# A change to a kernel

A Trainium2 kernel in raw Bass. Each change is traced through the code before it is run; then its result is given, and at the end why.

## The inputs

The reference program's inputs, by name, type and shape:

~~~text
x: float32 [128, 128, 512]
adj: float32 [128, 128]
L0_gnn_Wq: float32 [512, 512]
L0_gnn_bq: float32 [512]
L0_gnn_Wk: float32 [512, 512]
L0_gnn_bk: float32 [512]
L0_gnn_Wv: float32 [512, 512]
L0_gnn_bv: float32 [512]
L0_gnn_Wo: float32 [512, 512]
L0_gnn_bo: float32 [512]
L1_gnn_Wq: float32 [512, 512]
L1_gnn_bq: float32 [512]
L1_gnn_Wk: float32 [512, 512]
L1_gnn_bk: float32 [512]
L1_gnn_Wv: float32 [512, 512]
L1_gnn_bv: float32 [512]
~~~

## The kernel

This version passes the check below. Parts that the changes do not touch are left out, as marked.

~~~python
from contextlib import ExitStack
import concourse.bass as bass
from concourse import mybir
F32 = mybir.dt.float32
F32R = mybir.dt.float32r
ALU = mybir.AluOpType
ACT = mybir.ActivationFunctionType
P = 128
NODES = 128
D = 512
H = 8
HD = D // H
HB = 4
HALVES = H // HB
NC = D // P
GB = 2
T = GB * NODES
SCALE = 1.0 / 8.0
EPS = 1e-5
SQ = 32
BLK = P // SQ
MASKED = -1000000000.0
BIG = 3.0e38
WEIGHTS = ["q0", "k0", "v0", "o0", "q1", "k1", "v1"]
N_STAGE = 6
DVE_W = 2
FIRST_W = 6
assert HD * 2 == P and NC * 2 == H and HB == NC
def adj_resnorm_kernel(nc, x_tok, x_feat, adj, wts, biases, out):
    G = x_feat.shape[0]
    def live(group):
        return not isinstance(group, int) or 0 <= group < G
    with ExitStack() as ctx:
        def sb(name, shape, dt=F32):
            return ctx.enter_context(nc.sbuf_tensor(name, shape, dt))
        def ps(name, shape):
            return ctx.enter_context(nc.psum_tensor(name, shape, F32))
        def sem(name):
            return ctx.enter_context(nc.semaphore(name))
# ... lines 40 to 50 left out
        x1_res = sb("x1_res", [P, GB, D])
        prob = [sb(f"prob{b}", [P, HALVES, HB, NODES]) for b in range(GB)]
        blocks_t = sb("blocks_t", [P, BLK, HALVES, HB, SQ])
        prob_t = [sb(f"prob_t{b}", [P, BLK, HALVES, HB, SQ]) for b in range(GB)]
# ... lines 55 to 58 left out
        x1_turned = [place.rearrange("p (n c t) -> p n c t", n=BLK, c=NC)
                     for place in (prob_t[1][:].rearrange("p n i h q -> p (n i h q)")[:, :D], y[:, 1, :])]
        xt_raw = y[:].rearrange("p b (c n) -> p (b c) n", n=T)
        at1 = [s[:].rearrange("p i h n -> p (i h n)")[:, :D] for s in prob]
        ident = sb("ident", [P, P])
        mask = [sb(f"mask{l}", [P, NODES]) for l in range(2)]
        bo_row = sb("bo_row", [P, D])
        bv1_row = sb("bv1_row", [P, D])
# ... lines 67 to 80 left out
        ps_proj = [ps(f"ps_proj{i}", [P, 512]) for i in range(2)]
        ps_score = [[ps(f"ps_score{b}{i}", [P, HB, NODES]) for i in range(HALVES)] for b in range(GB)]
        ps_att = ps("ps_att", [P, 512])
        ps_turn = ps("ps_turn", [P, NC, P])
        staged = [sem(f"staged{i}") for i in range(N_STAGE)]
        w_hi_set = sem("w_hi_set")
        w_lo_set = sem("w_lo_set")
        small_in = sem("small_in")
        consts_set = sem("consts_set")
        dve_passed = sem("dve_passed")
        sp_passed = sem("sp_passed")
        mask_step = sem("mask_step")
        ident_set = sem("ident_set")
        bv_split = sem("bv_split")
        bv_wo_done = sem("bv_wo_done")
        bo_set = sem("bo_set")
# ... lines 97 to 119 left out
        att_done = [sem(f"att_done{l}") for l in range(2)]
        at_hi_set = sem("at_hi_set")
        at_lo_set = sem("at_lo_set")
        wo_done = sem("wo_done")
        at1_set = sem("at1_set")
        back_done = sem("back_done")
        sum_set = [sem(f"sum_set{l}") for l in range(2)]
        stats_set = [sem(f"stats_set{l}") for l in range(2)]
        mean_set = [sem(f"mean_set{l}") for l in range(2)]
# ... lines 129 to 135 left out
        x1_res_set = sem("x1_res_set")
        def need(eng, semaphore, value):
            if not isinstance(value, int) or value > 0:
                eng.wait_ge(semaphore, value)
        def steps(eng, phase_a, phase_b, last_steps, between=None):
            for g in range(3):
                phase_a(g)
                if g == 0 and between:
                    between()
                phase_b(g)
            with eng.Fori(3, G) as g:
                phase_a(g)
                phase_b(g)
            last_steps()
        def emptied(g, u):
            def of_layer(l, group, i):
                if i < 4:
                    return (q_lo_set if i < 2 else k_raw_set)[l], group * 2 + i % 2 + 1
                return v_set[l], group * 2 + i - 3
# ... lines 155 to 159 left out
        def need_bank(eng, g, u):
            for back in range(2, 14, 2):
                s, n = (g, u - back) if u >= back else (g - 1, u - back + 14)
                if isinstance(s, int) and s < 0:
                    return
                last = emptied(s, n)
                if last:
                    eng.wait_ge(*last)
                    return
        def k_block(part, i, e):
            return part[e * HD:(e + 1) * HD, :, 2 * i:2 * i + 2, e, :]
        def k_source(e):
            return k_raw[e * HD:(e + 1) * HD].rearrange("p c (b n) -> p b c n", b=GB)
        def x0_half(part, half):
            return part[:, half * NC // 2:(half + 1) * NC // 2, :]
        def x1_part(part, b):
            return part[1][:, :, b * NODES:(b + 1) * NODES].rearrange("p c (n t) -> p c n t", n=BLK)
        block = ctx.enter_context(nc.Block())
        @block.sync
        def _(sp):
# ... lines 180 to 191 left out
            def phase_a(g):
                if live(g - 1):
                    carry_x1(g - 1, 0)
                if live(g - 2):
                    carry_blocks(1, g - 2, 0)
                if live(g - 1):
                    carry_x1(g - 1, 1)
                if live(g) and not (isinstance(g, int) and g == 0):
                    need(sp, ln_set[0], g * 2)
                    sp.dma_start(x_res[:], x_tok[g]).then_inc(x_in, 16)
                if live(g - 2):
                    carry_blocks(1, g - 2, 1)
                    store(g - 2, 0)
            def carry_blocks(l, group, b):
                if l == 0 and live(group - 2):
                    sp.wait_ge(att_done[1], (group - 2) * 2 + b + 1)
                elif l == 1 and live(group + 1):
                    sp.wait_ge(att_done[0], (group + 1) * 2 + b + 1)
                else:
                    need(sp, att_done[l], group * 2 + b - 1)
                sp.sem_inc(sp_passed, 1)
                m = group + 1 if l == 1 else group - 1
                if b == 1 and live(m) and (l == 1 or not live(group - 2)):
                    sp.wait_ge(x1_hi_set, m * 2 + 1)
                    sp.sem_inc(sp_passed, 1)
                    sp.wait_ge(x1_lo_set, m * 2 + 1)
                    sp.sem_inc(sp_passed, 1)
                sp.wait_ge(blocks_set[l], group * 4 + 2 * b + 2)
                for n in range(BLK):
                    sp.dma_start(prob_t[b][:, n].rearrange("p e c q -> p (e c q)"),
                                 blocks_t[n * SQ:(n + 1) * SQ].rearrange("p n e c q -> p n (e c q)")
                                 ).then_inc(probt_in[l], 16)
            def carry_x1(m, b):
                if b == 0:
                    sp.wait_ge(att_done[0], m * 2 + 2)
                    sp.sem_inc(sp_passed, 1)
                sp.wait_ge(x1_blocks_set, m * 2 + b + 1)
                for n in range(BLK):
                    sp.dma_start(x1_turned[b][:, n].rearrange("p c t -> p (c t)"),
                                 x1_blocks[b][n * SQ:(n + 1) * SQ].rearrange("p (n k) -> p n k", n=BLK)
                                 ).then_inc(x1t_in[b], 16)
            def load_raw(g, half):
                need(sp, x0_hi_set, g * 2)
                need(sp, x0_lo_set, g * 2)
                sp.sem_inc(sp_passed, 1)
                if live(g - 2):
                    sp.wait_ge(x1_hi_set, (g - 1) * 2)
                    sp.sem_inc(sp_passed, 1)
                    sp.wait_ge(x1_lo_set, (g - 1) * 2)
                    sp.sem_inc(sp_passed, 1)
                if live(g - 3):
                    sp.wait_ge(y_out[half], (g - 2) * 16)
                    sp.sem_inc(sp_passed, 1)
                sp.dma_start(x0_half(xt_raw, half), x0_half(x_feat[g], half)).then_inc(raw_in[half], 16)
            def store(j, b):
                sp.wait_ge(ln_set[1], j * 2 + b + 1)
                sp.dma_start(out[j, b], y[:, b, :]).then_inc(y_out[b], 16)
            def phase_b(g):
                y_unused = not live(g - 2)
                if y_unused and live(g + 1):
                    load_raw(g + 1, 0)
                    load_raw(g + 1, 1)
                if live(g):
                    carry_blocks(0, g, 0)
                if not y_unused and live(g + 1):
                    load_raw(g + 1, 0)
                if live(g):
                    carry_blocks(0, g, 1)
                if live(g - 2):
                    store(g - 2, 1)
                if not y_unused and live(g + 1):
                    load_raw(g + 1, 1)
            def last_steps():
                carry_x1(G - 1, 0)
                carry_x1(G - 1, 1)
                carry_blocks(1, G - 2, 0)
                carry_blocks(1, G - 2, 1)
                store(G - 2, 0)
                carry_blocks(1, G - 1, 0)
                store(G - 2, 1)
                carry_blocks(1, G - 1, 1)
                store(G - 1, 0)
                store(G - 1, 1)
            for g in range(3):
                phase_a(g)
# ... lines 277 to 286 left out
        def _(pe):
            def project_t(l, ps_out, w, chunks, done):
                for i, m in enumerate(chunks):
                    cols = slice(m * P, m * P + P)
                    for c in range(NC):
                        parts = [(w_hi[w], xt_hi[l]), (w_hi[w], xt_lo[l]), (w_lo[w], xt_hi[l])]
                        for n, (wp, xp) in enumerate(parts):
                            last = pe.matmul(ps_out[:, i * T:(i + 1) * T], wp[:, c, cols], xp[:, c, :],
                                             start=(c == 0 and n == 0), stop=(c == NC - 1 and n == 2))
                last.then_inc(done, 1)
            def project(ps_out, hi, lo, w, done):
                for c in range(NC):
                    parts = [(hi(c), w_hi[w]), (hi(c), w_lo[w]), (lo(c), w_hi[w])]
                    for n, (xp, wp) in enumerate(parts):
                        last = pe.matmul(ps_out[:, :], xp, wp[:, c, :],
                                         start=(c == 0 and n == 0), stop=(c == NC - 1 and n == 2))
                last.then_inc(done, 1)
            def unit(l, g, u, group, i):
                need_bank(pe, g, u)
                bank = ps_proj[u % 2]
                if i < 4:
                    project_t(l, bank, ("q" if i < 2 else "k") + str(l), (2 * (i % 2), 2 * (i % 2) + 1), qk_done[l])
                else:
                    tok = slice((i - 4) * NODES, (i - 3) * NODES)
                    project(bank, lambda c: xt_hi[l][:, c, tok], lambda c: xt_lo[l][:, c, tok], f"v{l}", v_done[l])
            def scores(l, group, b, banks_free, count):
                pe.wait_ge(q_lo_set[l], group * 2 + 2)
                pe.wait_ge(k_lo_even_set[l], group * 2 + 2)
                pe.wait_ge(k_lo_odd_set[l], group * 2 + 2)
                tok = slice(b * NODES, (b + 1) * NODES)
                for i in range(HALVES):
                    need(pe, banks_free, count + 2 * b + i + 1)
                    for c in (2 * i, 2 * i + 1):
                        ps_pair = ps_score[b][i][:, 2 * (c % 2):2 * (c % 2) + 2, :]
                        parts = [(q_hi, k_hi), (q_hi, k_lo), (q_lo, k_hi)]
                        for n, (qp, kp) in enumerate(parts):
                            last = pe.matmul(ps_pair, qp[:, c, tok], kp[:, b, c], start=(n == 0), stop=(n == 2))
                    last.then_inc(score_done[l], 1)
            def attend(l, group, b):
                pe.wait_ge(probt_in[l], (group * 2 + b + 1) * 16 * BLK)
                pe.wait_ge(v_set[l], group * 2 + b + 1)
                for c in range(NC):
                    for e in range(2):
                        h = 2 * c + e
                        last = pe.matmul(ps_att[e * HD:(e + 1) * HD, c * NODES:(c + 1) * NODES],
                                         v[l][b][:, h * HD:(h + 1) * HD], prob_t[b][:, :, h // HB, h % HB, :],
                                         start=True, stop=True)
                last.then_inc(att_done[l], 1)
            def wo(group, b):
                pe.wait_ge(at_hi_set, group * 2 + b + 1)
                pe.wait_ge(at_lo_set, group * 2 + b + 1)
                need_bank(pe, group, 12 + b)
                project(ps_proj[b], lambda c: at_hi[:, c, :], lambda c: at_lo[:, c, :], "o0", wo_done)
            def transpose_back(j, b):
                pe.wait_ge(at1_set, j * 2 + b + 1)
                need(pe, sum_set[1], j * 2 + b)
                for c in range(NC):
                    last = pe.transpose(ps_turn[:, c, :], at1[b][:, c * NODES:(c + 1) * NODES], ident[:])
                last.then_inc(back_done, 1)
            def phase_a(g):
                j, m = g - 2, g - 1
                att, proj = live(j), live(g)
                def layer0_unit(i):
                    if proj:
                        if i == 0:
                            pe.wait_ge(x0_hi_set, g * 2 + 2)
                            pe.wait_ge(x0_lo_set, g * 2 + 2)
                        if isinstance(g, int) and g == 0 and i % 2 == 0:
                            pe.wait_ge(w_hi_set, i + 2)
                            pe.wait_ge(w_lo_set, i + 2)
                        unit(0, g, i, g, i)
                if att:
                    free = (masked_set[0], m * 4) if live(m) else (masked_set[1], j * 4 - 4)
                    scores(1, j, 0, *free)
                    scores(1, j, 1, *free)
                if live(m):
                    wo(m, 1)
                layer0_unit(0)
                layer0_unit(1)
                layer0_unit(2)
                layer0_unit(3)
                if att:
                    if live(m):
                        need(pe, at_hi_set, g * 2)
                        need(pe, at_lo_set, g * 2)
                    else:
                        need(pe, at1_set, j * 2)
                    attend(1, j, 0)
                layer0_unit(4)
                if att:
                    transpose_back(j, 0)
                layer0_unit(5)
                if att:
                    pe.wait_ge(at1_set, j * 2 + 1)
                    attend(1, j, 1)
            def phase_b(g):
                j, m = g - 2, g - 1
                att, proj = live(g), live(m)
                def layer1_unit(i):
                    if proj:
                        if i == 0:
                            pe.wait_ge(x1_hi_set, m * 2 + 2)
                            pe.wait_ge(x1_lo_set, m * 2 + 2)
                        if isinstance(g, int) and g == 1 and i == 0:
                            pe.wait_ge(w_hi_set, 2 * len(WEIGHTS))
                            pe.wait_ge(w_lo_set, 2 * len(WEIGHTS))
                        unit(1, g, 6 + i, m, i)
                if att:
                    free = (masked_set[1], j * 4) if live(j) else (masked_set[0], g * 4 - 4)
                    scores(0, g, 0, *free)
                if live(j):
                    transpose_back(j, 1)
                if att:
                    scores(0, g, 1, *free)
                layer1_unit(0)
                layer1_unit(1)
                layer1_unit(2)
                layer1_unit(3)
                layer1_unit(4)
                if att:
                    if isinstance(g, int) and g == 0:
                        pe.wait_ge(bo_set, 1)
                    if live(j):
                        pe.wait_ge(at1_set, j * 2 + 2)
                    else:
                        need(pe, at_hi_set, g * 2)
                        need(pe, at_lo_set, g * 2)
                    attend(0, g, 0)
                layer1_unit(5)
                if att:
                    wo(g, 0)
                    attend(0, g, 1)
            def last_steps():
                j, m = G - 2, G - 1
                def layer1_unit(i):
                    unit(1, G, 6 + i, m, i)
# ... lines 423 to 431 left out
                pe.wait_ge(at_lo_set, G * 2)
                attend(1, j, 0)
                layer1_unit(3)
                transpose_back(j, 0)
                attend(1, j, 1)
                layer1_unit(4)
                transpose_back(j, 1)
                scores(1, m, 0, masked_set[1], m * 4 - 4)
                scores(1, m, 1, masked_set[1], m * 4 - 4)
                layer1_unit(5)
                for b in range(GB):
                    pe.wait_ge(at1_set, m * 2 + b)
                    attend(1, m, b)
                    transpose_back(m, b)
            def bias_product():
                pe.wait_ge(ident_set, 2)
                pe.wait_ge(bv_split, 2)
                pe.wait_ge(w_hi_set, FIRST_W + 2)
                pe.wait_ge(w_lo_set, FIRST_W + 2)
                project(ps_att, lambda c: at_hi[:, c, :], lambda c: at_lo[:, c, :], "o0", bv_wo_done)
            steps(pe, phase_a, phase_b, last_steps, bias_product)
        @block.scalar
        def _(act):
# ... lines 455 to 463 left out
            def weight_high(i):
                n, half = halves[i]
                act.wait_ge(staged[i % N_STAGE], 16 * (i // N_STAGE + 1))
                act.wait_ge(w_hi_set, i)
                act.activation(w_hi[n][:, 2 * half:2 * half + 2, :].rearrange("p c n -> p (c n)"),
                               stage[i % N_STAGE], ACT.Copy).then_inc(w_hi_set, 1)
            for i in range(DVE_W, FIRST_W):
                weight_high(i)
            act.wait_ge(small_in, 16 * 9)
            def zero_k():
                act.wait_ge(zeros_set, 1)
                for part in (k_hi, k_lo):
                    for b in range(GB):
                        act.activation(part[:, b].rearrange("p c e n -> p (c e n)"), x1[:].rearrange("p b n -> p (b n)"),
                                       ACT.Copy).then_inc(zeros_set, 1)
            def qk_out(l, u, group, i, taken_by, times, split_by, halves_split):
                act.wait_ge(qk_done[l], group * 4 + i + 1)
# ... lines 481 to 485 left out
                for n in range(2):
# ... lines 487 to 494 left out
                    last = act.activation(dst, src, ACT.Identity, bias=bias[:, m:m + 1])
                last.then_inc((q_hi_set if i < 2 else k_raw_set)[l], 1)
            def v_out(l, u, group, b, used_by, times):
                act.wait_ge(v_done[l], group * 2 + b + 1)
                need(act, att_done[used_by], times)
                act.activation(v[l][b][:], ps_proj[u % 2][:, :], ACT.Copy).then_inc(v_set[l], 1)
            def exps(l, group, b, i):
                act.wait_ge(masked_set[l], group * 4 + 2 * b + i + 1)
                for n in range(HB):
                    last = act.activation(prob[b][:, i, n, :], prob[b][:, i, n, :], ACT.Exp,
                                          bias=neg_max[l][b][:, i, n:n + 1], scale=-1.0,
                                          accum_out=row_sum[l][b][:, i, n:n + 1])
                last.then_inc(exp_set[l], 1)
            def x1_high(m, b):
                act.wait_ge(x1t_in[b], (m + 1) * 16 * BLK)
                need(act, qk_done[1], m * 4)
                need(act, v_done[1], m * 2)
                act.activation(x1_part(xt_hi, b), x1_turned[b].rearrange("p n c t -> p c n t"), ACT.Copy
                               ).then_inc(x1_hi_set, 1)
            def at1_copy(j, b):
                act.wait_ge(att_done[1], j * 2 + b + 1)
                act.wait_ge(blocks_set[1], j * 4 + 2 * b + 2)
                act.activation(at1[b], ps_att[:], ACT.Copy).then_inc(at1_set, 1)
            def phase_a(g):
                j, m = g - 2, g - 1
                att, proj, xt = live(j), live(g), live(m)
                def q_or_k(i):
                    if proj:
                        l, last = (1, j) if att else (0, g - 1)
                        qk_out(0, i, g, i, l, last * 4 + 4,
                               *((0, g * 2 + 1) if i == 3 else (l, last * 2 + 2)))
                def at1_out(b):
                    if att:
                        at1_copy(j, b)
                def more_weights(i):
                    if isinstance(g, int) and g == 0:
                        weight_high(FIRST_W + 2 * i)
                        weight_high(FIRST_W + 2 * i + 1)
                if att:
                    exps(1, j, 0, 0)
                    exps(1, j, 0, 1)
                if att:
                    exps(1, j, 1, 0)
                q_or_k(0)
                if isinstance(g, int) and g == 0:
                    zero_k()
                if att:
                    exps(1, j, 1, 1)
                q_or_k(1)
                if xt:
                    x1_high(m, 0)
                more_weights(0)
                q_or_k(2)
                more_weights(1)
                q_or_k(3)
                more_weights(2)
                more_weights(3)
                at1_out(0)
                if xt:
                    x1_high(m, 1)
                if proj:
                    v_out(0, 4, g, 0, *((1, j * 2 + 1) if att else (0, g * 2 - 1)))
                    v_out(0, 5, g, 1, 0, g * 2)
            def phase_b(g):
                j, m = g - 2, g - 1
                att, proj = live(g), live(m)
                def q_or_k(i):
                    if proj:
                        l, last = (0, g) if att else (1, m - 1)
                        qk_out(1, 6 + i, m, i, l, last * 4 + 4,
                               *((1, m * 2 + 1) if i == 3 else (l, last * 2 + 2)))
                def at_high(b):
                    if att:
                        act.wait_ge(att_done[0], g * 2 + b + 1)
                        need(act, wo_done, g * 2 + b)
                        act.activation(at_hi[:].rearrange("p c n -> p (c n)"), ps_att[:], ACT.Copy
                                       ).then_inc(at_hi_set, 1)
                if live(j):
                    at1_copy(j, 1)
                if att:
                    exps(0, g, 0, 0)
                    exps(0, g, 0, 1)
                q_or_k(0)
                if att:
                    exps(0, g, 1, 0)
                q_or_k(1)
                if att:
                    exps(0, g, 1, 1)
                q_or_k(2)
                q_or_k(3)
                at_high(0)
                if proj:
                    v_out(1, 10, m, 0, *((0, g * 2 + 1) if att else (1, m * 2 - 1)))
                    v_out(1, 11, m, 1, 1, m * 2)
                at_high(1)
# ... lines 590 to 613 left out
        def _(dve):
# ... lines 615 to 624 left out
            def x0_high(group, half):
                need(dve, qk_done[0], group * 4)
                need(dve, v_done[0], group * 2)
                dve.wait_ge(raw_in[half], (group + 1) * 16)
                dve.tensor_copy(x0_half(xt_hi[0], half), x0_half(xt_raw, half)).then_inc(x0_hi_set, 1)
# ... lines 630 to 634 left out
            def constants():
                dve.tensor_scalar(mask[0][:], mask[0][:], -1.0, 1.0, ALU.mult, ALU.add).then_inc(mask_step, 1)
                dve.wait_ge(mask_step, 1)
                dve.tensor_scalar(mask[0][:], mask[0][:], MASKED / SCALE, None, ALU.mult).then_inc(mask_step, 1)
                dve.tensor_scalar(mask[1][:], mask[1][:], 0.0, MASKED / SCALE, ALU.is_equal, ALU.mult).then_inc(mask_step, 1)
                dve.wait_ge(mask_step, 3)
                dve.tensor_copy(at_hi[:], bv0_col[:].unsqueeze(2).to_broadcast([P, NC, NODES])).then_inc(bv_split, 1)
                dve.wait_ge(bv_split, 1)
                dve.tensor_tensor(at_lo[:], bv0_col[:].unsqueeze(2).to_broadcast([P, NC, NODES]),
                                  at_hi[:].bitcast(F32), ALU.subtract).then_inc(bv_split, 1)
                dve.wait_ge(zeros_set, 1 + 2 * GB)
            def mask_scores(l, group, b, halves=range(HALVES)):
                if 0 in halves:
                    if l == 0 and live(group - 2):
                        need(dve, back_done, (group - 2) * 2 + b + 1)
                    elif l == 1 and live(group + 1):
                        need(dve, blocks_set[0], (group + 1) * 4 + 2 * b + 2)
                    else:
                        need(dve, blocks_set[l], group * 4 + 2 * b - 2)
                        if l == 1:
                            need(dve, back_done, group * 2 + b - 1)
                for i in halves:
                    dve.wait_ge(score_done[l], group * 4 + 2 * b + i + 1)
                    dve.sem_inc(dve_passed, 1)
                    for n in range(HB):
                        last = dve.tensor_tensor_reduce(prob[b][:, i, n, :], ps_score[b][i][:, n, :], mask[l][:],
                                                        -SCALE, BIG, ALU.add, ALU.min,
                                                        neg_max[l][b][:, i, n:n + 1])
                    last.then_inc(masked_set[l], 1)
            def invert_sums(l, group, b):
                for i in range(HALVES):
                    dve.wait_ge(exp_set[l], group * 4 + 2 * b + i + 1)
                    dve.reciprocal(inv_sum[l][b][:, i, :], row_sum[l][b][:, i, :]).then_inc(inv_set[l], 1)
            def q_low(l, u, group, i):
                dve.wait_ge(q_hi_set[l], group * 2 + i + 1)
                for n in range(2):
                    m = 2 * i + n
                    last = dve.scalar_tensor_tensor(q_lo[:, m, :], ps_proj[u % 2][:, n * T:(n + 1) * T],
                                                    bq_col[l][:, m:m + 1], q_hi[:, m, :].bitcast(F32),
                                                    ALU.add, ALU.subtract)
                last.then_inc(q_lo_set[l], 1)
            def k_split(l, group, i):
                dve.wait_ge(k_raw_set[l], group * 2 + i + 1)
                for e in range(2):
                    hi, raw = k_block(k_hi, i, e), k_source(e)
                    dve.tensor_copy(hi, raw).then_inc(k_hi_set[l], 1)
                dve.wait_ge(k_hi_set[l], group * 4 + 2 * i + 2)
                dve.tensor_tensor(k_block(k_lo, i, 1), raw, hi.bitcast(F32), ALU.subtract).then_inc(k_lo_odd_set[l], 1)
            def statistics(l, group, b):
                done = group * 2 + b + 1
                row = (x_res if l == 0 else y)[:, b, :]
                dve.wait_ge(sum_set[l], done)
                dve.bn_stats(stats[l][:, b, :], row).then_inc(stats_set[l], 1)
                dve.wait_ge(stats_set[l], done)
                dve.sem_inc(dve_passed, 1)
                dve.bn_aggr(mean_var[l][:, b, :], stats[l][:, b, :]).then_inc(mean_set[l], 1)
                dve.wait_ge(mean_set[l], done)
                dve.tensor_scalar(var_eps[l][:, b:b + 1], mean_var[l][:, b, 1:2], EPS, None, ALU.add
                                  ).then_inc(eps_set[l], 1)
            def normalise(l, group, b):
                done = group * 2 + b + 1
                dve.wait_ge(rstd_set[l], done)
                if l == 0:
                    need(dve, x1_blocks_set, done - 2)
                    need(dve, x1_res_set, done - 2)
                src, dst = (x_res, x1) if l == 0 else (y, y)
                dve.tensor_scalar(dst[:, b, :], src[:, b, :], mean_var[l][:, b, 0:1], rstd[l][:, b:b + 1],
                                  ALU.subtract, ALU.mult).then_inc(ln_set[l], 1)
            def transpose_blocks(l, group, b, carried, times):
                need(dve, carried, times)
                if l == 1 and b == 0 and live(group + 1):
                    dve.wait_ge(x1t_in[0], (group + 2) * 16 * BLK)
                for i in range(HALVES):
                    dve.wait_ge(norm_set[l], group * 4 + 2 * b + i + 1)
                    dve.transpose(blocks_t[:, :, i].rearrange("p n h q -> p h n q"),
                                  prob[b][:, i].rearrange("p h (n k) -> p h n k", k=SQ)).then_inc(blocks_set[l], 1)
            def transpose_x1(m, b):
                if b == 0:
                    dve.wait_ge(probt_in[0], (m + 1) * 2 * 16 * BLK)
                else:
                    dve.wait_ge(x0_lo_set, m * 2 + 4 if live(m + 1) else G * 2)
# ... lines 716 to 720 left out
            def x1_low(m, b):
                dve.wait_ge(x1_hi_set, m * 2 + b + 1)
                dve.tensor_tensor(x1_part(xt_lo, b), x1_turned[b].rearrange("p n c t -> p c n t"),
                                  x1_part(xt_hi, b).bitcast(F32), ALU.subtract).then_inc(x1_lo_set, 1)
            def residual1(j, b):
                dve.wait_ge(back_done, j * 2 + b + 1)
                dve.wait_ge(x0_lo_set, j * 2 + 6 if live(j + 2) else G * 2)
                dve.wait_ge(x1t_in[1], (j + 2 if live(j + 1) else G) * 16 * BLK)
                dve.wait_ge(x1_lo_set, j * 2 + 4 if live(j + 1) else G * 2)
                if not isinstance(j, int) or j > 0:
                    dve.wait_ge(y_out[b], j * 16)
                dve.wait_ge(x1_res_set, j * 2 + b + 1)
                dve.tensor_tensor(y[:, b, :], ps_turn[:].rearrange("p c n -> p (c n)"), x1_res[:, b, :], ALU.add).then_inc(sum_set[1], 1)
            def at_low(g, b):
                dve.wait_ge(at_hi_set, g * 2 + b + 1)
                dve.tensor_tensor(at_lo[:].rearrange("p c n -> p (c n)"), ps_att[:],
                                  at_hi[:].rearrange("p c n -> p (c n)").bitcast(F32), ALU.subtract
                                  ).then_inc(at_lo_set, 1)
            def residual0(g, b):
                dve.wait_ge(wo_done, g * 2 + b + 1)
                dve.wait_ge(x_res_set, g + 1)
                dve.tensor_tensor(x_res[:, b, :], ps_proj[b][:, :], x_res[:, b, :], ALU.add).then_inc(sum_set[0], 1)
            def phase_a(g):
                j, m = g - 2, g - 1
                per = 2 * 16 * BLK
                def more_weights(i):
                    if isinstance(g, int) and g == 0:
                        weight_low(FIRST_W + 2 * i)
                        weight_low(FIRST_W + 2 * i + 1)
                if live(j):
                    mask_scores(1, j, 0, (0,))
                if live(m) and live(g):
                    x0_high(g, 1)
                if live(j):
                    mask_scores(1, j, 0, (1,))
                if live(m):
                    normalise(0, m, 0)
                    transpose_x1(m, 0)
                if live(j):
                    mask_scores(1, j, 1, (0,))
                    invert_sums(1, j, 0)
                    mask_scores(1, j, 1, (1,))
                if live(m):
                    residual0(m, 1)
                    statistics(0, m, 1)
                if live(g):
                    q_low(0, 0, g, 0)
                if live(j):
                    transpose_blocks(1, j, 0, *((probt_in[0], g * per) if live(m) else (probt_in[1], j * per)))
                if isinstance(g, int) and g == 0:
                    constants()
                if live(m):
                    normalise(0, m, 1)
                if live(g):
                    q_low(0, 1, g, 1)
                if live(m):
                    transpose_x1(m, 1)
                    x1_low(m, 0)
                more_weights(0)
                if live(j):
                    invert_sums(1, j, 1)
                if live(g):
                    k_split(0, g, 0)
                more_weights(1)
                if live(j):
                    transpose_blocks(1, j, 1, probt_in[1], j * per + per // 2)
                if live(g):
                    k_split(0, g, 1)
                more_weights(2)
                more_weights(3)
                if live(m):
                    x1_low(m, 1)
                if live(j):
                    residual1(j, 0)
                    statistics(1, j, 0)
                    normalise(1, j, 0)
            def phase_b(g):
                j, m = g - 2, g - 1
                per = 2 * 16 * BLK
                att = live(g)
                if att:
                    mask_scores(0, g, 0)
                    mask_scores(0, g, 1)
                    invert_sums(0, g, 0)
                if live(m):
                    q_low(1, 6, m, 0)
                if att:
                    transpose_blocks(0, g, 0, *((probt_in[1], j * per + per) if live(j) else (probt_in[0], g * per)))
                if live(m):
                    q_low(1, 7, m, 1)
                if att:
                    invert_sums(0, g, 1)
                if live(m):
                    k_split(1, m, 0)
                if att:
                    transpose_blocks(0, g, 1, probt_in[0], g * per + per // 2)
                if live(j):
                    residual1(j, 1)
                    statistics(1, j, 1)
                if att:
                    at_low(g, 0)
                if live(j):
                    normalise(1, j, 1)
                if live(m):
                    k_split(1, m, 1)
                if not isinstance(g, int) or g + 1 < G:
                    x0_high(g + 1, 0)
                if att:
                    residual0(g, 0)
                    statistics(0, g, 0)
                    at_low(g, 1)
            def last_steps():
# ... lines 833 to 848 left out
                q_low(1, 7, m, 1)
                transpose_blocks(1, j, 1, probt_in[1], j * per + per // 2)
                k_split(1, m, 0)
                k_split(1, m, 1)
                residual1(j, 0)
                statistics(1, j, 0)
                normalise(1, j, 0)
                mask_scores(1, m, 0)
                mask_scores(1, m, 1)
                residual1(j, 1)
                statistics(1, j, 1)
                invert_sums(1, m, 0)
                normalise(1, j, 1)
                transpose_blocks(1, m, 0, probt_in[1], m * per)
                invert_sums(1, m, 1)
                transpose_blocks(1, m, 1, probt_in[1], m * per + per // 2)
                for b in range(GB):
                    residual1(m, b)
                    statistics(1, m, b)
                    normalise(1, m, b)
            def add_bias_product():
                dve.wait_ge(w_lo_set, 2 * len(WEIGHTS))
                dve.wait_ge(bv_wo_done, 1)
                dve.tensor_tensor(bo_row[:], ps_att[:], bo_row[:], ALU.add).then_inc(bo_set, 1)
            for g in range(3):
                phase_a(g)
# ... lines 875 to 883 left out
        @block.gpsimd
        def _(pool):
            pool.memset(x1[:], 0.0).then_inc(zeros_set, 1)
            pool.memset(ident[:], 0.0).then_inc(ident_set, 1)
            pool.wait_ge(ident_set, 1)
            pool.affine_select(out=ident[:], in_=ident[:], compare_op=ALU.not_equal, fill=1.0, base=0,
                               pattern=[[-1, P]], channel_multiplier=1).then_inc(ident_set, 1)
            def x0_low(group, half):
                pool.wait_ge(x0_hi_set, group * 2 + half + 1)
                pool.tensor_tensor(x0_half(xt_lo[0], half), x0_half(xt_raw, half), x0_half(xt_hi[0], half).bitcast(F32),
                                   ALU.subtract).then_inc(x0_lo_set, 1)
            def inverse_deviation(l, group, b):
                done = group * 2 + b + 1
                pool.wait_ge(eps_set[l], done)
                need(pool, ln_set[l], done - 2)
                pool.tensor_tensor(rstd[l][:, b:b + 1], var_eps[l][:, b:b + 1], minus_half[:], ALU.pow
                                   ).then_inc(rstd_set[l], 1)
            def normalise_probs(l, group, b):
                for i in range(HALVES):
                    pool.wait_ge(inv_set[l], group * 4 + 2 * b + i + 1)
                    pool.tensor_tensor(prob[b][:, i], prob[b][:, i],
                                       inv_sum[l][b][:, i, :].unsqueeze(2).to_broadcast([P, HB, NODES]), ALU.mult
                                       ).then_inc(norm_set[l], 1)
            def k_low_even(l, group, i):
                pool.wait_ge(k_hi_set[l], group * 4 + 2 * i + 1)
                pool.tensor_tensor(k_block(k_lo, i, 0), k_source(0), k_block(k_hi, i, 0).bitcast(F32), ALU.subtract
                                   ).then_inc(k_lo_even_set[l], 1)
            def copy_x1(m, b):
                pool.wait_ge(ln_set[0], m * 2 + b + 1)
                need(pool, sum_set[1], m * 2 + b - 1)
                pool.tensor_tensor(x1_res[:, b, :], x1[:, b, :], bv1_row[:], ALU.add).then_inc(x1_res_set, 1)
            def phase_a(g):
                j, m = g - 2, g - 1
                if live(m) and live(g):
                    x0_low(g, 1)
                if live(j):
                    normalise_probs(1, j, 0)
                if live(m):
                    inverse_deviation(0, m, 1)
                if live(j):
                    normalise_probs(1, j, 1)
                if live(g):
                    k_low_even(0, g, 0)
                    k_low_even(0, g, 1)
                    pool.wait_ge(x_in, (g + 1) * 16)
                    if isinstance(g, int) and g == 0:
                        pool.wait_ge(bo_set, 1)
                    pool.tensor_tensor(x_res[:], x_res[:], bo_row[:].unsqueeze(1).to_broadcast([P, GB, D]), ALU.add
                                       ).then_inc(x_res_set, 1)
                if live(j):
                    inverse_deviation(1, j, 0)
            def phase_b(g):
                j, m = g - 2, g - 1
                if live(g):
                    normalise_probs(0, g, 0)
                    normalise_probs(0, g, 1)
                if live(m):
                    k_low_even(1, m, 0)
                if live(j):
                    inverse_deviation(1, j, 1)
                if live(m):
                    k_low_even(1, m, 1)
                    copy_x1(m, 0)
                    copy_x1(m, 1)
                if live(g):
                    if not isinstance(g, int) or g + 1 < G:
                        x0_low(g + 1, 0)
                    inverse_deviation(0, g, 0)
            def last_steps():
# ... lines 953 to 965 left out
                inverse_deviation(1, m, 1)
            pool.memset(minus_half[:], -0.5).then_inc(consts_set, 1)
            pool.wait_ge(consts_set, 1)
            x0_low(0, 0)
            x0_low(0, 1)
# ... lines 971 to 979 left out
def kernel(**inputs):
# ... lines 981 to 1003 left out
    aps = {n: nc.dram_tensor(n, a.shape, mybir.dt.from_np(a.dtype), kind="ExternalInput").ap()
           for n, a in arrays.items()}
    out = nc.dram_tensor("out", (groups, GB, NODES, D), F32, kind="ExternalOutput").ap()
# ... lines 1007 to 1011 left out
~~~

## The check

Each version is built for the chip and then run in the instruction-level simulator with its race detector on. The run must end, and the outputs must be finite and agree with the reference within bounds. A version can fail by a data race, a semaphore race, a deadlock, NaN or inf, wrong values, a read of memory that it has not written, or a refusal by the build. The simulator fills memory that was never written with NaN and refuses most reads of bytes that still belong to an earlier tile. The race detector takes semaphore waits and drains, with what follows from them, as order. Queue order serves between TensorE's matmuls and transposes, except in the row-tile case below; on another engine it does not order a compute instruction's write after an earlier compute instruction's read, whatever the distance. It also counts as data races, when nothing orders them, two engines on one PSUM bank and 32-partition quadrant, reads included; two matmuls from different row tiles of one tiling mode into one bank and quadrant; and two Pool instructions in which different Q7 cores both read or both write the same 16 partitions, the cores being counted from each operand's start partition. A wait on an engine's compute instruction covers its earlier compute instructions. Most reads of SBUF or PSUM bytes last written under another tensor's name are refused, padding included.

## Change 1, to the kernel above

~~~diff
--- before.py
+++ after.py
@@ -59,8 +59,11 @@
         x1_turned = [place.rearrange("p (n c t) -> p n c t", n=BLK, c=NC)
                      for place in (prob_t[1][:].rearrange("p n i h q -> p (n i h q)")[:, :D], y[:, 1, :])]
         xt_raw = y[:].rearrange("p b (c n) -> p (b c) n", n=T)
-        at1 = [s[:].rearrange("p i h n -> p (i h n)")[:, :D] for s in prob]
-        ident = sb("ident", [P, P])
+        prob_flat = [s[:].rearrange("p i h n -> p (i h n)") for s in prob]
+        at1 = [s[:, :D].rearrange("p (c n q) -> p c n q", n=BLK, q=SQ) for s in prob_flat]
+        at1_blocks = [s[:, D:] for s in prob_flat]
+        at1_turned = [s[:].rearrange("p n i h q -> p (n i h q)")[:, :D].rearrange("p (r c f) -> p r c f", r=BLK, c=NC)
+                      for s in prob_t]
         mask = [sb(f"mask{l}", [P, NODES]) for l in range(2)]
         bo_row = sb("bo_row", [P, D])
         bv1_row = sb("bv1_row", [P, D])
@@ -81,7 +84,6 @@
         ps_proj = [ps(f"ps_proj{i}", [P, 512]) for i in range(2)]
         ps_score = [[ps(f"ps_score{b}{i}", [P, HB, NODES]) for i in range(HALVES)] for b in range(GB)]
         ps_att = ps("ps_att", [P, 512])
-        ps_turn = ps("ps_turn", [P, NC, P])
         staged = [sem(f"staged{i}") for i in range(N_STAGE)]
         w_hi_set = sem("w_hi_set")
         w_lo_set = sem("w_lo_set")
@@ -90,7 +92,6 @@
         dve_passed = sem("dve_passed")
         sp_passed = sem("sp_passed")
         mask_step = sem("mask_step")
-        ident_set = sem("ident_set")
         bv_split = sem("bv_split")
         bv_wo_done = sem("bv_wo_done")
         bo_set = sem("bo_set")
@@ -122,7 +123,8 @@
         at_lo_set = sem("at_lo_set")
         wo_done = sem("wo_done")
         at1_set = sem("at1_set")
-        back_done = sem("back_done")
+        at1_blocks_set = sem("at1_blocks_set")
+        at1_in = [sem(f"at1_in{b}") for b in range(GB)]
         sum_set = [sem(f"sum_set{l}") for l in range(2)]
         stats_set = [sem(f"stats_set{l}") for l in range(2)]
         mean_set = [sem(f"mean_set{l}") for l in range(2)]
@@ -201,7 +203,7 @@
                     sp.dma_start(x_res[:], x_tok[g]).then_inc(x_in, 16)
                 if live(g - 2):
                     carry_blocks(1, g - 2, 1)
-                    store(g - 2, 0)
+                    carry_at1(g - 2, 0)
             def carry_blocks(l, group, b):
                 if l == 0 and live(group - 2):
                     sp.wait_ge(att_done[1], (group - 2) * 2 + b + 1)
@@ -209,6 +211,11 @@
                     sp.wait_ge(att_done[0], (group + 1) * 2 + b + 1)
                 else:
                     need(sp, att_done[l], group * 2 + b - 1)
+                if l == 0 and live(group - 2):
+                    sp.sem_inc(sp_passed, 1)
+                    sp.wait_ge(sum_set[1], (group - 2) * 2 + b + 1)
+                elif l == 1 and not live(group + 1):
+                    need(sp, sum_set[1], group * 2 + b - 1)
                 sp.sem_inc(sp_passed, 1)
                 m = group + 1 if l == 1 else group - 1
                 if b == 1 and live(m) and (l == 1 or not live(group - 2)):
@@ -221,6 +228,14 @@
                     sp.dma_start(prob_t[b][:, n].rearrange("p e c q -> p (e c q)"),
                                  blocks_t[n * SQ:(n + 1) * SQ].rearrange("p n e c q -> p n (e c q)")
                                  ).then_inc(probt_in[l], 16)
+            def carry_at1(j, b):
+                sp.wait_ge(att_done[1], j * 2 + b + 1)
+                sp.sem_inc(sp_passed, 1)
+                sp.wait_ge(at1_blocks_set, j * 2 + b + 1)
+                for n in range(BLK):
+                    sp.dma_start(at1_turned[b][:, n].rearrange("p c f -> p (c f)"),
+                                 at1_blocks[b][n * SQ:(n + 1) * SQ].rearrange("p (n k) -> p n k", n=BLK)
+                                 ).then_inc(at1_in[b], 16)
             def carry_x1(m, b):
                 if b == 0:
                     sp.wait_ge(att_done[0], m * 2 + 2)
@@ -251,8 +266,12 @@
                 if y_unused and live(g + 1):
                     load_raw(g + 1, 0)
                     load_raw(g + 1, 1)
+                if live(g - 2):
+                    carry_at1(g - 2, 1)
                 if live(g):
                     carry_blocks(0, g, 0)
+                if live(g - 2):
+                    store(g - 2, 0)
                 if not y_unused and live(g + 1):
                     load_raw(g + 1, 0)
                 if live(g):
@@ -266,10 +285,14 @@
                 carry_x1(G - 1, 1)
                 carry_blocks(1, G - 2, 0)
                 carry_blocks(1, G - 2, 1)
+                carry_at1(G - 2, 0)
+                carry_at1(G - 2, 1)
                 store(G - 2, 0)
                 carry_blocks(1, G - 1, 0)
                 store(G - 2, 1)
                 carry_blocks(1, G - 1, 1)
+                carry_at1(G - 1, 0)
+                carry_at1(G - 1, 1)
                 store(G - 1, 0)
                 store(G - 1, 1)
             for g in range(3):
@@ -337,12 +360,6 @@
                 pe.wait_ge(at_lo_set, group * 2 + b + 1)
                 need_bank(pe, group, 12 + b)
                 project(ps_proj[b], lambda c: at_hi[:, c, :], lambda c: at_lo[:, c, :], "o0", wo_done)
-            def transpose_back(j, b):
-                pe.wait_ge(at1_set, j * 2 + b + 1)
-                need(pe, sum_set[1], j * 2 + b)
-                for c in range(NC):
-                    last = pe.transpose(ps_turn[:, c, :], at1[b][:, c * NODES:(c + 1) * NODES], ident[:])
-                last.then_inc(back_done, 1)
             def phase_a(g):
                 j, m = g - 2, g - 1
                 att, proj = live(j), live(g)
@@ -373,8 +390,6 @@
                         need(pe, at1_set, j * 2)
                     attend(1, j, 0)
                 layer0_unit(4)
-                if att:
-                    transpose_back(j, 0)
                 layer0_unit(5)
                 if att:
                     pe.wait_ge(at1_set, j * 2 + 1)
@@ -394,9 +409,6 @@
                 if att:
                     free = (masked_set[1], j * 4) if live(j) else (masked_set[0], g * 4 - 4)
                     scores(0, g, 0, *free)
-                if live(j):
-                    transpose_back(j, 1)
-                if att:
                     scores(0, g, 1, *free)
                 layer1_unit(0)
                 layer1_unit(1)
@@ -432,19 +444,16 @@
                 pe.wait_ge(at_lo_set, G * 2)
                 attend(1, j, 0)
                 layer1_unit(3)
-                transpose_back(j, 0)
+                pe.wait_ge(at1_set, j * 2 + 1)
                 attend(1, j, 1)
                 layer1_unit(4)
-                transpose_back(j, 1)
                 scores(1, m, 0, masked_set[1], m * 4 - 4)
                 scores(1, m, 1, masked_set[1], m * 4 - 4)
                 layer1_unit(5)
                 for b in range(GB):
                     pe.wait_ge(at1_set, m * 2 + b)
                     attend(1, m, b)
-                    transpose_back(m, b)
             def bias_product():
-                pe.wait_ge(ident_set, 2)
                 pe.wait_ge(bv_split, 2)
                 pe.wait_ge(w_hi_set, FIRST_W + 2)
                 pe.wait_ge(w_lo_set, FIRST_W + 2)
@@ -514,7 +523,8 @@
             def at1_copy(j, b):
                 act.wait_ge(att_done[1], j * 2 + b + 1)
                 act.wait_ge(blocks_set[1], j * 4 + 2 * b + 2)
-                act.activation(at1[b], ps_att[:], ACT.Copy).then_inc(at1_set, 1)
+                act.activation(at1[b], ps_att[:].rearrange("p (c q n) -> p c n q", c=NC, n=BLK), ACT.Copy
+                               ).then_inc(at1_set, 1)
             def phase_a(g):
                 j, m = g - 2, g - 1
                 att, proj, xt = live(j), live(g), live(m)
@@ -646,13 +656,13 @@
             def mask_scores(l, group, b, halves=range(HALVES)):
                 if 0 in halves:
                     if l == 0 and live(group - 2):
-                        need(dve, back_done, (group - 2) * 2 + b + 1)
+                        need(dve, at1_in[b], (group - 1) * 16 * BLK)
                     elif l == 1 and live(group + 1):
                         need(dve, blocks_set[0], (group + 1) * 4 + 2 * b + 2)
                     else:
                         need(dve, blocks_set[l], group * 4 + 2 * b - 2)
                         if l == 1:
-                            need(dve, back_done, group * 2 + b - 1)
+                            need(dve, at1_in[b], group * 16 * BLK)
                 for i in halves:
                     dve.wait_ge(score_done[l], group * 4 + 2 * b + i + 1)
                     dve.sem_inc(dve_passed, 1)
@@ -722,15 +732,20 @@
                 dve.wait_ge(x1_hi_set, m * 2 + b + 1)
                 dve.tensor_tensor(x1_part(xt_lo, b), x1_turned[b].rearrange("p n c t -> p c n t"),
                                   x1_part(xt_hi, b).bitcast(F32), ALU.subtract).then_inc(x1_lo_set, 1)
+            def transpose_at1(j, b):
+                dve.wait_ge(at1_set, j * 2 + b + 1)
+                dve.transpose(at1_blocks[b].rearrange("p (n c f) -> p c n f", n=BLK, c=NC), at1[b]
+                              ).then_inc(at1_blocks_set, 1)
             def residual1(j, b):
-                dve.wait_ge(back_done, j * 2 + b + 1)
+                dve.wait_ge(at1_in[b], (j + 1) * 16 * BLK)
                 dve.wait_ge(x0_lo_set, j * 2 + 6 if live(j + 2) else G * 2)
                 dve.wait_ge(x1t_in[1], (j + 2 if live(j + 1) else G) * 16 * BLK)
                 dve.wait_ge(x1_lo_set, j * 2 + 4 if live(j + 1) else G * 2)
                 if not isinstance(j, int) or j > 0:
                     dve.wait_ge(y_out[b], j * 16)
                 dve.wait_ge(x1_res_set, j * 2 + b + 1)
-                dve.tensor_tensor(y[:, b, :], ps_turn[:].rearrange("p c n -> p (c n)"), x1_res[:, b, :], ALU.add).then_inc(sum_set[1], 1)
+                total, other = (t[:, b, :].rearrange("p (c r f) -> p r c f", c=NC, r=BLK) for t in (y, x1_res))
+                dve.tensor_tensor(total, at1_turned[b], other, ALU.add).then_inc(sum_set[1], 1)
             def at_low(g, b):
                 dve.wait_ge(at_hi_set, g * 2 + b + 1)
                 dve.tensor_tensor(at_lo[:].rearrange("p c n -> p (c n)"), ps_att[:],
@@ -791,23 +806,31 @@
                 if live(m):
                     x1_low(m, 1)
                 if live(j):
-                    residual1(j, 0)
-                    statistics(1, j, 0)
-                    normalise(1, j, 0)
+                    transpose_at1(j, 0)
             def phase_b(g):
                 j, m = g - 2, g - 1
                 per = 2 * 16 * BLK
                 att = live(g)
+                if live(j):
+                    transpose_at1(j, 1)
                 if att:
                     mask_scores(0, g, 0)
-                    mask_scores(0, g, 1)
+                if live(j):
+                    residual1(j, 0)
+                    statistics(1, j, 0)
+                if att:
                     invert_sums(0, g, 0)
                 if live(m):
                     q_low(1, 6, m, 0)
                 if att:
+                    mask_scores(0, g, 1, (0,))
                     transpose_blocks(0, g, 0, *((probt_in[1], j * per + per) if live(j) else (probt_in[0], g * per)))
                 if live(m):
                     q_low(1, 7, m, 1)
+                if att:
+                    mask_scores(0, g, 1, (1,))
+                if live(j):
+                    normalise(1, j, 0)
                 if att:
                     invert_sums(0, g, 1)
                 if live(m):
@@ -849,19 +872,23 @@
                 q_low(1, 7, m, 1)
                 transpose_blocks(1, j, 1, probt_in[1], j * per + per // 2)
                 k_split(1, m, 0)
+                transpose_at1(j, 0)
                 k_split(1, m, 1)
+                transpose_at1(j, 1)
                 residual1(j, 0)
                 statistics(1, j, 0)
                 normalise(1, j, 0)
                 mask_scores(1, m, 0)
-                mask_scores(1, m, 1)
                 residual1(j, 1)
                 statistics(1, j, 1)
+                mask_scores(1, m, 1)
                 invert_sums(1, m, 0)
                 normalise(1, j, 1)
                 transpose_blocks(1, m, 0, probt_in[1], m * per)
                 invert_sums(1, m, 1)
                 transpose_blocks(1, m, 1, probt_in[1], m * per + per // 2)
+                transpose_at1(m, 0)
+                transpose_at1(m, 1)
                 for b in range(GB):
                     residual1(m, b)
                     statistics(1, m, b)
@@ -884,10 +911,6 @@
         @block.gpsimd
         def _(pool):
             pool.memset(x1[:], 0.0).then_inc(zeros_set, 1)
-            pool.memset(ident[:], 0.0).then_inc(ident_set, 1)
-            pool.wait_ge(ident_set, 1)
-            pool.affine_select(out=ident[:], in_=ident[:], compare_op=ALU.not_equal, fill=1.0, base=0,
-                               pattern=[[-1, P]], channel_multiplier=1).then_inc(ident_set, 1)
             def x0_low(group, half):
                 pool.wait_ge(x0_hi_set, group * 2 + half + 1)
                 pool.tensor_tensor(x0_half(xt_lo[0], half), x0_half(xt_raw, half), x0_half(xt_hi[0], half).bitcast(F32),
@@ -930,12 +953,13 @@
                         pool.wait_ge(bo_set, 1)
                     pool.tensor_tensor(x_res[:], x_res[:], bo_row[:].unsqueeze(1).to_broadcast([P, GB, D]), ALU.add
                                        ).then_inc(x_res_set, 1)
-                if live(j):
-                    inverse_deviation(1, j, 0)
             def phase_b(g):
                 j, m = g - 2, g - 1
                 if live(g):
                     normalise_probs(0, g, 0)
+                if live(j):
+                    inverse_deviation(1, j, 0)
+                if live(g):
                     normalise_probs(0, g, 1)
                 if live(m):
                     k_low_even(1, m, 0)
~~~

### Trace

1. The diff, in order.
 - `at1` becomes a `p c n q` view of the first D floats of `prob[b]`; new views are `at1_blocks` (the last D) and `at1_turned` (the first D of `prob_t[b]`). `ident`, `ps_turn`, `ident_set` and `back_done` go; `at1_blocks_set` and `at1_in[b]` come.
 - SP: new `carry_at1`; `carry_blocks` gains `sum_set[1]` waits; `store(g-2, 0)` moves to phase_b; last_steps is extended.
 - PE: `transpose_back` goes, and last_steps gets `wait_ge(at1_set, j*2+1)`.
 - ACT: `at1_copy` permutes columns.
 - DVE: new `transpose_at1`; `mask_scores` and `residual1` wait on `at1_in`; phase_b and last_steps are reordered.
 - Pool: the ident setup goes, and `inverse_deviation(1, j, 0)` moves to phase_b.

2. Values. `ps_att` column c*128+q*4+n goes to `at1` column c*128+n*32+q. The 32×32 transpose of partition block B sends (32B+f, c, n, q) to (32B+q, c, n, f), stored at n*128+c*32+f of `at1_blocks`. The DMA for block B reads 32 partitions as (q, n, 128) and fills 128 partitions, so destination partition q*4+n is the node. Its contents are (c, f) in slot r=B. `residual1` places them at c*128+32r+f. For node 37 (q=9, n=1), feature 2*128+70 (c=2, B=2, f=6): partition 37, column 256+64+6=326. That is right, and equals what the old PE transpose gave.

3. Legality. ACT reads PSUM fp32 with an innermost step of 4, partitions on dim 0; the Trainium skill warns of cost for non-contiguous PSUM access only for matmuls and allows ScalarE reads at element alignment. The DVE transpose is SBUF to SBUF over 32×32 blocks with three free dims, like `transpose_blocks`. The DMA destination `p (c f)` merges to 128 contiguous floats, and its source keeps partitions in dim 0. All operands are F32. SBUF and PSUM use shrink.

4. Does `transpose_at1` overwrite probabilities still being read? It writes `prob[b]` half i=1. It waits `at1_set >= j*2+b+1`; ACT incremented that after `blocks_set[1] >= j*4+2*b+2`, so both block transposes had completed. The read of `at1` follows the same wait.

5. Can `mask_scores` overwrite `at1_blocks` while the DMA reads? For layer 0, group 2, b=0, the wait is `at1_in[0] >= 64`: four DMAs of 16, all of group 0. For group g it is (g-1)*64, i.e. j+1 carries. For layer 1, group G-1 it is (G-1)*64, carry G-2. Layer 1 with a live next group waits on `blocks_set[0]` of group+1, and DVE's own earlier mask of that group had waited for the carry. The split halves call `(0,)` first, so the wait is kept. Full counts are awaited, as the Trainium skill's DMA page requires, and the next carry's increments follow `residual1`, so no later DMA can fill this count.

6. `prob_t[b]` now has one more tenant, `at1_turned[b]`. `carry_at1(j, b)` waits `att_done[1] >= j*2+b+1`, so `attend(1, j, b)` has read. The next writer is `carry_blocks(0, j+2, b)`, which waits `sum_set[1] >= j*2+b+1`, i.e. `residual1(j, b)` has read. `carry_x1` of group j+2 follows it on SP, after `att_done[0]`; `carry_blocks(1, j+1, b)` also comes later. At the end `carry_blocks(1, G-1, b)` needs `sum_set[1] >= (G-1)*2+b-1`, exactly `residual1(G-2, b)`. Groups 0 and 1 have no at1 tenant. The x1 tenant of `prob_t[1]` was released by `x1_hi_set`/`x1_lo_set` waits in `carry_blocks(1, j, 1)`, ahead of `carry_at1(j, 1)`. No overlap remains.

7. `y`. `residual1(j, 0)` now runs in phase_b(g). Its waits that guard `y` are `x0_lo_set >= g*2+2`, `x1t_in[1] >= g*64`, `x1_lo_set >= g*2` and `y_out[0] >= j*16`; all come from phase_a(g) or before. `store(j, 0)` precedes `load_raw(g+1, 0)`, which waits `y_out[0] >= (g-1)*16`, including group j. Half 1 keeps store, then load.

8. Cycle test in the middle, phase_b(g). SP ends phase_a with `carry_at1(j, 0)`, fed by DVE's `transpose_at1(j, 0)` at the end of its phase_a, fed by ACT's `at1_out(0)`. DVE phase_b starts with `transpose_at1(j, 1)`, fed by ACT's first phase_b step. Then mask(g,0), residual1(j,0), statistics and invert follow. `q_low(1, 6)` needs ACT `q_or_k(0)`, which needs all scores of g; PE issues these using banks freed in phase_a, so delaying mask(g,1) closes nothing. `q_low(1, 7)` needs `exps(0,g,1,0)`, whose mask now stands before it. `normalise(1, j, 0)` needs Pool's `inverse_deviation(1, j, 0)`, behind only `normalise_probs(0, g, 0)`, whose sums are inverted already. SP's `store(j, 0)` sits before `carry_blocks(0, g, 1)`; nothing ahead of `normalise(1, j, 0)` needs that carry. `carry_blocks(0, g, 1)` needs `residual1(j, 1)`, which needs `transpose_blocks(0, g, 1)` ahead of it, fed by the b=0 carry. No cycle.

9. Early trips. With g=0 or 1 `live(g-2)` is false, so no at1 work; the mask halves keep order. PE scores at g=1 need `masked_set[0]` up to 4, reached in phase_b(0).

10. Last steps. `transpose_at1(j, 0)` follows `k_split(1, m, 0)`; unit 3's half-split wait needs only that first split. `transpose_at1(j, 1)` precedes mask(1,m,0). Could ACT hold `exps(1, m)` before `at1_copy(j, 1)`? Part of ACT's `last_steps` is left out; but the old PE ran `transpose_back(j, 1)` before `scores(1, m, 0)`, so the passing ACT order must copy first. The final `transpose_at1(m, 0)`, `(m, 1)` need only attends whose blocks were carried. Pool's `last_steps` is partly left out; moving `residual1(j, 1)` ahead of mask(1,m,1) supplies Pool earlier, not later.

11. Removed waits. PE still orders `ps_att`: `attend(1, j, 1)` waits `at1_set >= j*2+1` (added in last_steps), `attend(0, g, 0)` waits j*2+2, and the final loop waits m*2+b. `back_done` also gave DVE knowledge of PE, but q, k, xt and at writes have chains through `score_done`, `qk_done` and `wo_done`. DVE rewriting `mean_var[1]` is covered by `y_out`, after `ln_set[1]`. `bias_product` loses only the ident wait.

12. Semaphores. `at1_blocks_set` is raised only by DVE in order; `at1_in[b]` reuse is ordered through DVE. The count rises by one in total, far under 256 by the visible lists.

13. Weighing. No fault was found. The riskiest access is `carry_blocks(0, g, b)` overwriting `at1_turned[b]`; `sp.wait_ge(sum_set[1], (group - 2) * 2 + b + 1)` closes it. The left-out parts of `last_steps` carry the remaining doubt. The version should pass.

Verdict before the run: it passes the check (chance of passing: 87 in 100).

### Result

The version passed the check.

## Why change 1 passed

A near version failed with a data race:

~~~text
PsumBankConflict: PSUM bank conflict (core 0): PE WRITE(ps_att) and the earlier Activation READ(ps_att) both use PSUM bank 6, partitions 0-31, and nothing orders them: the earlier instruction is Activation instruction #3714 and engine PE is only synchronized with Activation instructions through #3711.
Prior Instruction I-2714 : ACT Activation wait:S[blocks_set1]>=250 out=[dt.float32@prob0_set:[[1024, 128], [1, 512]]] in=[dt.float32@ps_att_set:[[512, 128], [128, 4], [1, 4], [4, 32]], 0, 1, 0] func=ActivationFunctionType.Copy  update:S[at1_set]++1
[cut]
~~~

From that version to this one:

~~~diff
--- before.py
+++ after.py
@@ -445,4 +445,5 @@
                 attend(1, j, 0)
                 layer1_unit(3)
+                pe.wait_ge(at1_set, j * 2 + 1)
                 attend(1, j, 1)
                 layer1_unit(4)
~~~

`ps_att` is one buffer. `attend(1, j, 1)` overwrites what `attend(1, j, 0)` left there, so PE must know that ACT's `at1_copy(j, 0)` has read it. In the old `last_steps` that knowledge came from `transpose_back(j, 0)`, whose first line was `pe.wait_ge(at1_set, j * 2 + b + 1)`. The change deletes that block and puts `pe.wait_ge(at1_set, j * 2 + 1)` in its place. `phase_a` and the final loop over `m` carry waits of their own.

The near version lacks only that line. Its message names both accesses: PE writing `ps_att`, and an ACT Copy reading it with `wait:S[blocks_set1]>=250` and `S[at1_set]++1`. In `at1_copy`, `j * 4 + 2 * b + 2` is 250 for j = 62, b = 0, and the output is `prob0_set`, so this is `at1_copy(62, 0)`. The missing wait would have asked for 125. PE's knowledge ended at ACT #3711, before the copy, #3714. That the PE write is the tail's `attend(1, 62, 1)` follows from the differing line; the message gives no PE id.

The deciding rule is in the check and the message, that two engines on one PSUM bank and quadrant need an order, and the PSUM skill page says the same of the chip. The code adds that the write would replace data not yet copied.

The trace in hindsight. The forecast was right. Step 11 decided it: it takes up the waits lost with `transpose_back` and names "`attend(1, j, 1)` waits `at1_set >= j*2+1` (added in last_steps)". The near run confirms that this line is needed. Recounted: column 326 in step 2; 64 and (G-1)*64 in step 5; (G-1)*2+b-1 for `residual1(G-2, b)` in step 6; (g-1)*16 in step 7; three semaphores added and two removed in step 12. Step 10 rested partly on left-out lines of `last_steps` and inferred ACT's order from the old PE order; step 8 leaned on the partly hidden `qk_out`. The pass settles both doubts for the simulator. Step 11 ranked below step 13's choice, the `prob_t` reuse, whose wait no near run tests (not run).

To carry over. When an instruction block is removed from an engine, list the waits that led it and find, in every loop body and in the tail, which later write on that engine relied on them. Here the reuse of a PSUM buffer in the tail depended on the wait inside the removed transpose.
